# A change to a kernel

A Trainium2 kernel in raw Bass for eight cores. Each change is traced through the code before it is run; then its result is given, and at the end why.

## The inputs

The reference program's inputs, by name, type and shape, before any split over the cores:

~~~text
L0_attn_x: float32 [8, 2048, 1024]
L0_attn_time_decay: float32 [1024]
L0_attn_time_first: float32 [1024]
L0_attn_time_mix_k: float32 [1, 1, 1024]
L0_attn_time_mix_v: float32 [1, 1, 1024]
L0_attn_time_mix_r: float32 [1, 1, 1024]
L0_attn_W_k: float32 [1024, 1024]
L0_attn_W_v: float32 [1024, 1024]
L0_attn_W_r: float32 [1024, 1024]
L0_attn_W_o: float32 [1024, 1024]
L0_ffn_wqkv: float32 [2, 1024, 1536]
L0_ffn_q_scale: float32 [2, 64]
L0_ffn_k_scale: float32 [2, 64]
L0_ffn_wo: float32 [2, 512, 1024]
L0_ffn_ln_g: float32 [2, 1024]
L0_ffn_ln_b: float32 [2, 1024]
L0_ffn_w1: float32 [2, 1024, 5460]
L0_ffn_b1: float32 [2, 5460]
L0_ffn_w2: float32 [2, 2730, 1024]
L0_ffn_b2: float32 [2, 1024]
~~~

## The kernel

This version passes the check below. Parts that the changes do not touch are left out, as marked.

~~~python
import math
import numpy as np
from contextlib import ExitStack
import concourse.bass as bass
import concourse.mybir as mybir
from concourse.bass_utils import run_bass_kernel_spmd
F32 = mybir.dt.float32
BF16 = mybir.dt.bfloat16
AF = mybir.ActivationFunctionType
ALU = mybir.AluOpType
AX = mybir.AxisListType
T = 2048
D = 1024
# ... lines 14 to 22 left out
FT = 512
NF = T // FT
NT = T // 128
NPS = 4 * NF
# ... lines 27 to 74 left out
        self.sem = sem
# ... lines 76 to 78 left out
    def tick(self, *name):
        self.n += 1
        if name:
            self.table[name] = self.n
        return 1
    def at(self, *name):
        return self.table.get(name, 1) if self.dry else self.table[name]
# ... lines 86 to 92 left out
def build(nc):
# ... lines 94 to 116 left out
    with es:
        sem = lambda nm: es.enter_context(nc.semaphore(nm))
        pe_done, dve_done, act_done, pool_done = (
            Done(sem("pe_done")), Done(sem("dve_done")),
            Done(sem("act_done")), Done(sem("pool_done")))
# ... lines 122 to 152 left out
        def smw(nm):
            o, w = SMALL_OFF[nm]
            return SMW[:, o:o + w]
# ... lines 156 to 189 left out
        NU = fsb("NU", [128, CH], F32)
# ... lines 191 to 255 left out
        class Ffn:
            def __init__(self, l):
# ... lines 258 to 265 left out
                self.HB = bsb("HB", [128, CH, FT], BF16)
# ... lines 267 to 279 left out
                self.TP = [ps(f"tp{i}", 1024, BF16) for i in range(2)]
                pb.close()
        A, F = [], []
        for l in range(2):
            A.append(Attn(l))
            F.append(Ffn(l))
# ... lines 286 to 333 left out
        def out_pe(pe, g):
# ... lines 335 to 338 left out
            elif g == 13:
# ... lines 340 to 404 left out
        def qkv_pe(pe, l, n, w):
            R = A[l]
            if w == 0:
                pe.wait_ge(dve_done.sem, dve_done.at("hq", l, n, 1))
                if n == 1 and l:
                    pe.wait_ge(act_done.sem, act_done.at("gelu", 0, NF - 1, NJ - 1))
                    pe.wait_ge(dve_done.sem, dve_done.at("ys", 0, NF - 1, 3, 1))
# ... lines 412 to 414 left out
                elif n > 2:
# ... lines 416 to 426 left out
        def score_pe(pe, l, n, hp):
# ... lines 428 to 441 left out
            elif hp == 1:
# ... lines 443 to 445 left out
            elif hp == 2:
# ... lines 447 to 476 left out
        def ptr_pe(pe, l, n, hp, h):
# ... lines 478 to 483 left out
            elif u:
# ... lines 485 to 491 left out
            i.then_inc(pe_done.sem, pe_done.tick("tp", l, n, hp, h))
# ... lines 493 to 545 left out
        def attn_pe(pe, l):
            R = A[l]
            for n in range(3):
                if l == 0:
                    if n == 0:
                        pe.wait_ge(dve_done.sem, dve_done.at("dd", NPS - 1))
                    elif n == 1:
# ... lines 553 to 560 left out
                    qkv_pe(pe, l, n, w)
            pe.wait_ge(pool_done.sem, pool_done.at("qn", l, 0))
            qk_tr(pe, R.ptr()[:, 0:512], R.QKB[:, 0, 0:512])
            qk_tr(pe, R.ptr()[:, 512:1024], R.QKB[:, 0, 512:1024]
                  ).then_inc(pe_done.sem, pe_done.tick("qkt", l, 0))
            score_pe(pe, l, 0, 0)
            for n in range(NT):
                ahead = n + 2 < NT
                if ahead:
                    qkv_pe(pe, l, n + 2, 0)
                score_pe(pe, l, n, 1)
                ptr_pe(pe, l, n, 0, 0)
                if n:
                    pv_pe(pe, l, n - 1, 3)
                ptr_pe(pe, l, n, 0, 1)
                if ahead:
                    qkv_pe(pe, l, n + 2, 1)
                    qkv_pe(pe, l, n + 2, 2)
                if n:
                    ot_pe(pe, l, n - 1)
                pv_pe(pe, l, n, 0)
                ptr_pe(pe, l, n, 1, 0)
                if n:
                    wo_pe(pe, l, n - 1, 0)
                if n + 1 < NT:
                    qkt_pe(pe, l, n + 1)
                score_pe(pe, l, n, 2)
                ptr_pe(pe, l, n, 1, 1)
                if n:
                    wo_pe(pe, l, n - 1, 1)
                score_pe(pe, l, n, 3)
                ptr_pe(pe, l, n, 2, 0)
                pv_pe(pe, l, n, 1)
                ptr_pe(pe, l, n, 2, 1)
                if n + 1 < NT:
                    score_pe(pe, l, n + 1, 0)
                ptr_pe(pe, l, n, 3, 0)
                pv_pe(pe, l, n, 2)
                if n + 1 == NT:
                    zt_pe(pe, l, 0, 0)
                ptr_pe(pe, l, n, 3, 1)
            pv_pe(pe, l, NT - 1, 3)
            zt_pe(pe, l, 0, 1)
            ot_pe(pe, l, NT - 1)
            wo_pe(pe, l, NT - 1, 0)
            wo_pe(pe, l, NT - 1, 1)
        def tp(l, fb, p, half):
            if fb:
                return F[l].TP[half][:]
            return A[l].bank((0, 1, 2, 5)[2 * p + half]).bitcast(BF16)
        def zt_pe(pe, l, fb, p):
            R = F[l]
            pe.wait_ge(dve_done.sem, dve_done.at("zn", l, fb, 2 * p + 1))
            for half in range(2):
                if fb == 0:
# ... lines 616 to 623 stand in the diff
                        i = pe.transpose(
                            tp(l, fb, p, half)[:, cc * 256 + tt * 128:
                                               cc * 256 + tt * 128 + 128],
                            R.ZN[:, 2 * p + tt, c * 128:c * 128 + 128], cbf("ident"))
                i.then_inc(pe_done.sem, pe_done.tick("zt", l, fb, p, half))
# ... lines 629 to 635 stand in the diff
                        pe.wait_ge(dve_done.sem, dve_done.at("ya", l, NT - 1, 1))
                    if fb == 0 and j % 4 == 0:
                        pe.wait_ge(w1_in[l][j // 4], 16)
                    if fb or j >= 2:
                        pe.wait_ge(dve_done.sem,
                                   dve_done.at("hact", l, fb, j - 2) if j >= 2
                                   else dve_done.at("hact", l, fb - 1, NJ - 2 + j))
                    for bank, s_ in ((R.BG[jp], 2 * j + 1), (R.BA[jp], 2 * j)):
                        for kc in range(CH):
                            i = pe.matmul(bank[:],
                                          R.W1G[j // 4][:, kc, s_ % 8 * 128:
                                                        s_ % 8 * 128 + 128],
                                          R.HB[:, kc, :], start=(kc == 0),
                                          stop=(kc == CH - 1))
                        i.then_inc(pe_done.sem,
                                   pe_done.tick("w1g" if s_ % 2 else "w1a", l, fb, j))
                if fb == 0:
                    pe.wait_ge(w2_in[l], 96)
                for tc in range(4):
                    if l == 0 and fb == NF - 1 and tc == 3:
                        pe.wait_ge(act_done.sem, act_done.at("gelu", 0, fb, NJ - 2))
                        for n in range(3):
                            hq_pe(pe, 1, n)
                        pe.wait_ge(wa_in[1], 16)
                        for w in range(3):
                            qkv_pe(pe, 1, 0, w)
                    for half in range(2):
                        first = tc == 0 and half == 0
                        if first:
                            pe.wait_ge(dve_done.sem, dve_done.at("hact", l, fb, NJ - 3))
                            if fb:
                                pe.wait_ge(dve_done.sem, dve_done.at("ys", l, fb - 1, 3, 0))
                        elif fb or tc:
                            pe.wait_ge(dve_done.sem,
                                       dve_done.at("ys", l, fb, tc - 1, half) if tc
                                       else dve_done.at("ys", l, fb - 1, 3, 1))
                        for j in range(NJ):
                            if first and j >= NJ - 2:
                                pe.wait_ge(dve_done.sem, dve_done.at("hact", l, fb, j))
                            i = pe.matmul(R.BY[half][:],
                                          R.HACT[:, j, tc * 128:tc * 128 + 128],
# ... lines 677 to 684 stand in the diff
                    v.wait_ge(dve_done.sem, dve_done.n)
                v.bn_stats(BS[:, 6 * h:6 * h + 6], srcs[h]
                           ).then_inc(dve_done.sem, dve_done.tick())
            v.wait_ge(dve_done.sem, dve_done.n)
            v.bn_aggr(MV, BS[:]).then_inc(dve_done.sem, dve_done.tick(*name))
        def ln1_v(v, t):
            v.wait_ge(*xsem(t))
            stats_v(v, BS1, MV1[:, t, 0:2],
                    [xsrc(t)[:, 0:512], xsrc(t)[:, 512:1024]], "m1", t)
        def ln2_v(v, g):
            v.wait_ge(pe_done.sem, pe_done.at("o", g, 1))
            if g >= 2:
                v.wait_ge(act_done.sem, act_done.at("x1", g - 2))
            stats_v(v, BS2, MV2[:, g % 2, 0:2], [po(g)[:, 0:512], po(g)[:, 512:1024]],
                    "m2", g)
        def z_v(v, g):
            v.wait_ge(xb_in[g % 2], 16 * (g // 2 + 1))
            v.wait_ge(act_done.sem, act_done.at("r2", g))
            if g >= 2:
                v.wait_ge(act_done.sem, act_done.at("y0", g - 2))
                v.wait_ge(y0_out[g % 2], 16 * (g // 2))
            else:
                v.wait_ge(act_done.sem, act_done.at("h", 4 + g))
            for h in range(2):
                hs = slice(512 * h, 512 * h + 512)
                v.scalar_tensor_tensor(Z[:, g % 2, hs], po(g)[:, hs], MV2[:, g % 2, 2:3],
                                       XB[:, g % 2, hs], ALU.mult, ALU.add
                                       ).then_inc(dve_done.sem, dve_done.tick("z", g, h))
        def dx_v(v, b):
            v.wait_ge(act_done.sem, act_done.at("ht", 4 * b + 3))
            if b:
                v.wait_ge(pool_done.sem, pool_done.at("hc", b))
                v.wait_ge(act_done.sem, act_done.at("sc", 2, b - 1))
            for q in range(2):
                cs = slice(4 * q, 4 * q + 4)
                v.tensor_tensor(DX[:, cs, :], H[:, b % 2, cs, 2:FT + 2],
                                H[:, b % 2, cs, 1:FT + 1], ALU.subtract
                                ).then_inc(dve_done.sem, dve_done.tick("dx", b, q))
        def mix_v(v, m, b):
            X = (XK, XV, XR)[m]
            if b:
                v.wait_ge(act_done.sem, act_done.at("sc", m, b))
            else:
                v.wait_ge(dve_done.sem, dve_done.at("dx", 0, 0))
                for c in range(CH // 2):
                    v.tensor_scalar(X[:, c, :], DX[:, c, :], TM[:, m, c:c + 1], None,
                                    ALU.mult
                                    ).then_inc(dve_done.sem, dve_done.tick("sv0", m))
            for q in range(2):
                cs = slice(4 * q, 4 * q + 4)
                if b == 0:
                    if q:
                        v.wait_ge(act_done.sem, act_done.at("sc", m, 0))
                    else:
                        v.wait_ge(dve_done.sem, dve_done.at("sv0", m))
# ... lines 740 to 742 left out
        def decay_v(v, ps):
            p = ps % 4
            for j in range(2):
# ... lines 746 to 750 left out
                v.tensor_tensor_scan(PP[:, j, 1:FT + 1],
                                     smw("w")[:, oc:oc + 1].to_broadcast([128, FT]),
# ... lines 753 to 766 left out
            for j in range(2):
                oc = 2 * p + j
                v.tensor_scalar(E1[:, j, :], DD[:, j, :], smw("w")[:, oc:oc + 1], 0.0,
                                ALU.add, ALU.min
                                ).then_inc(dve_done.sem, dve_done.tick("d1", ps, j))
            for j in range(2):
                oc = 2 * p + j
                v.tensor_scalar(DP[:, j, :], DD[:, j, :], smw("w")[:, oc:oc + 1], 0.0,
# ... lines 775 to 830 left out
        def rwkv_v(v):
            v.wait_ge(smw_in, 16)
            v.tensor_scalar(NU[:], smw("u"), -1.0, None, ALU.mult
                            ).then_inc(dve_done.sem, dve_done.tick("nu"))
            for m, nm in enumerate(("tmk", "tmv", "tmr")):
                v.tensor_scalar(TM[:, m, :], smw(nm), 1.0, None, ALU.subtract
# ... lines 837 to 882 left out
        def rope_v(v, l, n, w):
# ... lines 884 to 890 left out
            if w == 0:
                if l and n == 0:
                    v.wait_ge(pe_done.sem, pe_done.at("w2", 0, NF - 1, 3, 1))
# ... lines 894 to 927 left out
        def pt_v(v, l, n, hp):
# ... lines 929 to 931 left out
            v.wait_ge(pe_done.sem, pe_done.at("tp", l, n, hp, 1))
# ... lines 933 to 954 left out
            v.wait_ge(pe_done.sem, pe_done.at("wo", l, n, half))
            yr = R.YR[:, n % 3, half * 512:half * 512 + 512]
            v.tensor_tensor(yr, yr, R.wo(half), ALU.add
                            ).then_inc(dve_done.sem, dve_done.tick("ya", l, n, half))
        def attn_v(v, l):
            for n in range(3):
                if l == 0 or n == 2:
                    hq_v(v, l, n)
                if n < 2:
                    rope_v(v, l, n, 0)
                    rope_v(v, l, n, 1)
                    ss_v(v, l, n)
            max_v(v, l, 0, 0)
            for n in range(NT):
                ahead = n + 2 < NT
                if ahead:
                    rope_v(v, l, n + 2, 0)
                max_v(v, l, n, 1)
                if n + 3 < NT:
                    hqh_v(v, l, n + 3, 0)
                if n:
                    on_v(v, l, n - 1)
                pt_v(v, l, n, 0)
                if ahead:
                    rope_v(v, l, n + 2, 1)
                else:
                    zs_v(v, l, 0, n + 2 - NT)
                if n:
                    ya_v(v, l, n - 1, 0)
                max_v(v, l, n, 2)
                if n + 3 < NT:
                    hqh_v(v, l, n + 3, 1)
                if n:
                    ya_v(v, l, n - 1, 1)
                pt_v(v, l, n, 1)
                max_v(v, l, n, 3)
                pt_v(v, l, n, 2)
                if ahead:
                    ss_v(v, l, n + 2)
                if not ahead:
                    zn_v(v, l, 0, n + 2 - NT)
                if n + 1 < NT:
                    max_v(v, l, n + 1, 0)
                else:
                    hb_v(v, l, 0, 0)
                pt_v(v, l, n, 3)
            on_v(v, l, NT - 1)
            hb_v(v, l, 0, 1)
            ya_v(v, l, NT - 1, 0)
            ya_v(v, l, NT - 1, 1)
        def lnstat_v(v, R, src, k, *name):
            for h in range(2):
                v.wait_ge(dve_done.sem, dve_done.n)
                v.bn_stats(R.BS[:, k, 6 * h:6 * h + 6], src[:, 512 * h:512 * h + 512]
                           ).then_inc(dve_done.sem, dve_done.tick())
# ... lines 1010 to 1018 stand in the diff
            R = F[l]
            v.wait_ge(act_done.sem, act_done.at("zr", l, fb, p))
            if fb:
                v.wait_ge(pe_done.sem, pe_done.at("zt", l, fb - 1, p, 1))
            for k in range(2):
                v.wait_ge(dve_done.sem, dve_done.n)
                v.tensor_scalar(R.ZN[:, 2 * p + k, :], R.YL[:, k, :],
                                R.MV[:, k, 0:1], R.MV[:, k, 2:3],
                                ALU.subtract, ALU.mult
                                ).then_inc(dve_done.sem,
                                           dve_done.tick("zn", l, fb, 2 * p + k))
        def hb_v(v, l, fb, p):
            R = F[l]
            for half in range(2):
                v.wait_ge(pe_done.sem, pe_done.at("zt", l, fb, p, half))
                for cc in range(4):
                    c = half * 4 + cc
                    v.wait_ge(dve_done.sem, dve_done.n)
                    v.tensor_scalar(R.HB[:, c, p * 256:p * 256 + 256],
                                    tp(l, fb, p, half)[:, cc * 256:cc * 256 + 256],
                                    smw(f"lng{l}")[:, c:c + 1],
                                    smw(f"lnb{l}")[:, c:c + 1], ALU.mult, ALU.add
                                    ).then_inc(dve_done.sem,
                                               dve_done.tick("hb", l, fb, p, half))
        def ffn_v(v, l):
            R = F[l]
            for fb in range(NF):
                for j in range(NJ):
                    jp = j % 2
                    v.wait_ge(pe_done.sem, pe_done.at("w1a", l, fb, j))
                    v.wait_ge(act_done.sem, act_done.at("gelu", l, fb, j))
                    v.wait_ge(dve_done.sem, dve_done.n)
                    v.scalar_tensor_tensor(R.HACT[:, j, :], R.BA[jp][:],
                                           smw(f"b1i{l}")[:, 2 * j:2 * j + 1],
# ... lines 1053 to 1062 stand in the diff
                        v.wait_ge(pe_done.sem, pe_done.at("w2", l, fb, tc, half))
                        v.wait_ge(pool_done.sem, pool_done.at("yb2", l, n))
                        v.wait_ge(dve_done.sem, dve_done.n)
                        ys = R.YS[:, n % 3, half * 512:half * 512 + 512]
                        v.tensor_tensor(ys, ys, R.BY[half][:], ALU.add
                                        ).then_inc(dve_done.sem,
                                                   dve_done.tick("ys", l, fb, tc, half))
                    if l == 0 and fb == NF - 1 and tc == 2:
                        hq_v(v, 1, 0)
# ... lines 1072 to 1079 stand in the diff
                        v.tensor_scalar(R.YS[:, n % 3, :], R.YS[:, n % 3, :],
                                        R.MV[:, 2 + n % 2, 0:1],
                                        R.MV[:, 2 + n % 2, 2:3],
                                        ALU.subtract, ALU.mult
                                        ).then_inc(dve_done.sem,
                                                   dve_done.tick("fn", n))
        def rstd1_s(s, MV, ready, *name):
            s.wait_ge(dve_done.sem, ready)
            s.activation(MV[:, 2:3], MV[:, 1:2], AF.Ln, bias=smw("eps")
                         ).then_inc(act_done.sem, act_done.tick())
            s.wait_ge(act_done.sem, act_done.n)
            s.activation(MV[:, 2:3], MV[:, 2:3], AF.Exp, scale=-0.5
                         ).then_inc(act_done.sem, act_done.tick(*name))
        def h_s(s, t):
            rstd1_s(s, MV1[:, t, :], dve_done.at("m1", t), "r1", t)
            s.wait_ge(pool_done.sem, pool_done.at("n1", t))
            if t >= 2:
                s.wait_ge(pe_done.sem, pe_done.at("tr", t - 2))
            s.activation(HT[:, t % 2, :], xsrc(t), AF.Identity,
                         bias=MV1[:, t, 3:4], scale=MV1[:, t, 2:3]
                         ).then_inc(act_done.sem, act_done.tick("h", t))
        def ht_s(s, t):
            b, tc = t // 4, t % 4
            s.wait_ge(pe_done.sem, pe_done.at("tr", t))
            if b >= 2 and tc == 0:
                s.wait_ge(dve_done.sem, dve_done.at("mix", 2, b - 2))
                s.wait_ge(pool_done.sem, pool_done.at("hc", b - 1))
            s.activation(H[:, b % 2, :, 2 + tc * 128:2 + tc * 128 + 128],
                         rot(rot_t(t)).bitcast(BF16).rearrange("p (c n) -> p c n", c=CH),
                         AF.Copy).then_inc(act_done.sem, act_done.tick("ht", t))
        def sc_s(s, m, b):
            X = (XK, XV, XR)[m]
            if b:
                s.wait_ge(pe_done.sem, pe_done.at("kvr"[m], 4 * b - 1, 1))
            for c in range(0 if b else CH // 2, CH):
                s.wait_ge(dve_done.sem, dve_done.at("dx", b, c // 4))
                s.activation(X[:, c, :], DX[:, c, :], AF.Copy, scale=TM[:, m, c:c + 1]
                             ).then_inc(act_done.sem, act_done.tick("sc", m, b))
        def vr_s(s, ps):
            k = ps % 2
            if ps >= 2:
                s.wait_ge(dve_done.sem, dve_done.at("nm", ps - 2))
            for j in range(2):
                s.wait_ge(pe_done.sem, pe_done.at("v", ps, j))
                s.activation(VT[:, k, j, :], rot(rot_v(ps, j)), AF.Copy
                             ).then_inc(act_done.sem, act_done.tick("vt", ps, j))
            if ps >= 2:
                s.wait_ge(dve_done.sem, dve_done.at("wk", ps - 2))
            for j in range(2):
                s.wait_ge(pe_done.sem, pe_done.at("r", ps, j))
                s.activation(RG[:, k, j, :], rot(rot_r(ps, j)), AF.Sigmoid
                             ).then_inc(act_done.sem, act_done.tick("rg", ps, j))
        def sg_s(s, ps):
            p, k = ps % 4, ps % 2
            s.wait_ge(dve_done.sem, dve_done.at("dd", ps))
            for j in range(2):
                oc = 2 * p + j
                s.activation(SG[:, k, j, :], DD[:, j, :], AF.Sigmoid,
                             bias=NU[:, oc:oc + 1]
                             ).then_inc(act_done.sem, act_done.tick("sg", ps, j))
        def e_s(s, ps):
# ... lines 1141 to 1146 left out
            s.activation(E2[:], DP[:], AF.Exp, scale=-1.0
                         ).then_inc(act_done.sem, act_done.tick("e2", ps))
        def rq_s(s, ps):
            s.wait_ge(dve_done.sem, dve_done.at("qd", ps))
            s.activation(QD[:], QD[:], AF.Ln, bias=smw("one9")
# ... lines 1152 to 1155 left out
            s.activation(RQ[:], QD[:], AF.Exp, scale=-1.0
                         ).then_inc(act_done.sem, act_done.tick("rq", ps))
        def y0_s(s, g):
# ... lines 1159 to 1162 left out
            s.activation(ZJ[:], Z[:, g % 2, :], AF.Square, bias=MV3[:, g % 2, 0:1],
# ... lines 1164 to 1166 left out
            s.activation(MV3[:, g % 2, 2:3], MV3[:, g % 2, 1:2], AF.Ln,
                         scale=1.0 / D, bias=smw("eps")
                         ).then_inc(act_done.sem, act_done.tick("l3", g))
            s.wait_ge(act_done.sem, act_done.at("l3", g))
            s.activation(MV3[:, g % 2, 2:3], MV3[:, g % 2, 2:3], AF.Exp, scale=-0.5
# ... lines 1172 to 1174 left out
            s.activation(X1T[:, g % 2, :], Z[:, g % 2, :], AF.Identity,
                         bias=MV2[:, g % 2, 3:4]
# ... lines 1177 to 1179 left out
            s.activation(Z[:, g % 2, :], Z[:, g % 2, :], AF.Identity,
                         bias=MV3[:, g % 2, 3:4], scale=MV3[:, g % 2, 2:3]
# ... lines 1182 to 1222 left out
        def sq_s(s, l, n, w):
            R = A[l]
            s.wait_ge(pe_done.sem, pe_done.at("g" + "qkv"[w], l, n))
            if l and n == 0 and w == 0:
                s.wait_ge(pe_done.sem, pe_done.at("w2", 0, NF - 1, 3, 1))
# ... lines 1228 to 1236 left out
        def rn_s(s, l, n):
# ... lines 1238 to 1244 left out
            s.activation(R.RN[:, n % 4, :], R.RN[:, n % 4, :], AF.Exp, scale=-0.5
# ... lines 1246 to 1261 left out
        def ex_s(s, l, n, hp, h):
# ... lines 1263 to 1266 left out
            if h == 0:
                s.wait_ge(dve_done.sem, dve_done.at("nb", l, n, hp))
                if u >= 2:
                    s.wait_ge(pe_done.sem, pe_done.at("tp", l, (u - 2) // 4, (u - 2) % 4, 1))
# ... lines 1271 to 1274 left out
            s.activation(R.PRB[:, u % 2, h, 0:nk], S[:, 640 * h:640 * h + nk],
                         AF.Exp, bias=R.MX[:, u % 2, h:h + 1],
                         accum_out=R.SM[:, n % 2, 2 * hp + h:2 * hp + h + 1]
                         ).then_inc(act_done.sem, act_done.tick("ex", l, n, hp, h))
        def pt_s(s, l, n, hp):
# ... lines 1280 to 1282 left out
            s.wait_ge(pe_done.sem, pe_done.at("tp", l, n, hp, 0))
            if u >= 2:
                s.wait_ge(pe_done.sem, pe_done.at("pv", l, (u - 2) // 4, (u - 2) % 4))
            s.activation(R.PTB[:, u % 2, 0, 0:nk], R.ptr()[:, 0:nk], AF.Copy
                         ).then_inc(act_done.sem, act_done.tick("pt", l, n, hp, 0))
        def of_s(s, l, n):
            R = A[l]
            s.wait_ge(pe_done.sem, pe_done.at("ot", l, n))
            if n >= 2:
                s.wait_ge(pe_done.sem, pe_done.at("wo", l, n - 2, 1))
            s.activation(R.OF[:, n % 2, :, :],
                         R.ptr()[:, 0:512].rearrange("p (c n) -> p c n", c=4), AF.Copy
                         ).then_inc(act_done.sem, act_done.tick("of", l, n))
        def attn_s(s, l):
            for n in range(2):
                sq_s(s, l, n, 0)
                sq_s(s, l, n, 1)
                vr_s2(s, l, n)
                rn_s(s, l, n)
            qz_s(s, l, 0)
            kr_s(s, l, 0)
            for n in range(NT):
                ahead = n + 2 < NT
                ex_s(s, l, n, 0, 0)
                ex_s(s, l, n, 0, 1)
                if ahead:
                    sq_s(s, l, n + 2, 0)
                pt_s(s, l, n, 0)
                if ahead:
                    sq_s(s, l, n + 2, 1)
                ex_s(s, l, n, 1, 0)
                if n:
                    of_s(s, l, n - 1)
                if ahead:
                    vr_s2(s, l, n + 2)
                ex_s(s, l, n, 1, 1)
                pt_s(s, l, n, 1)
                if n + 1 < NT:
                    qz_s(s, l, n + 1)
                    kr_s(s, l, n + 1)
                ex_s(s, l, n, 2, 0)
                ex_s(s, l, n, 2, 1)
                if not ahead:
                    p = n + 2 - NT
                    rstd_s(s, F[l], 0, 2, dve_done.at("zv", l, 0, 2 * p + 1),
                           "zr", l, 0, p)
                pt_s(s, l, n, 2)
                ex_s(s, l, n, 3, 0)
                ex_s(s, l, n, 3, 1)
                if ahead:
                    rn_s(s, l, n + 2)
                pt_s(s, l, n, 3)
            of_s(s, l, NT - 1)
        def rstd_s(s, R, k, w, ready, *name):
            s.wait_ge(dve_done.sem, ready)
            s.wait_ge(act_done.sem, act_done.n)
            s.activation(R.MV[:, k:k + w, 2:3], R.MV[:, k:k + w, 1:2], AF.Ln,
                         bias=smw("eps")).then_inc(act_done.sem, act_done.tick())
# ... lines 1341 to 1346 stand in the diff
                for j in range(NJ):
                    jp = j % 2
                    s.wait_ge(pe_done.sem, pe_done.at("w1g", l, fb, j))
                    if fb or j >= 2:
                        s.wait_ge(dve_done.sem,
                                  dve_done.at("hact", l, fb, j - 2) if j >= 2
                                  else dve_done.at("hact", l, fb - 1, NJ - 2 + j))
                    s.wait_ge(act_done.sem, act_done.n)
                    s.activation(R.GE[:, jp, :], R.BG[jp][:], AF.Gelu,
# ... lines 1356 to 1368 stand in the diff
                            ).then_inc(pool_done.sem, pool_done.tick(*name))
        def nz_g(g, q):
            g.wait_ge(dve_done.sem, dve_done.at("m1", q))
            g.wait_ge(pool_done.sem, pool_done.at("n2", q))
            if q >= 2:
                g.wait_ge(act_done.sem, act_done.at("y0", q - 2))
            g.tensor_tensor(MV3[:, q % 2, 0:1], MV2[:, q % 2, 3:4], MV1[:, q, 0:1],
                            ALU.subtract
                            ).then_inc(pool_done.sem, pool_done.tick("nz", q))
        def n3_g(g, q):
            g.wait_ge(act_done.sem, act_done.at("r3", q))
            g.tensor_tensor(MV3[:, q % 2, 3:4], MV3[:, q % 2, 0:1], MV3[:, q % 2, 2:3],
                            ALU.mult
                            ).then_inc(pool_done.sem, pool_done.tick("n3", q))
        def n1_g(g, t):
            if t >= 2:
                g.wait_ge(act_done.sem, act_done.at("h", t - 2))
            negmean_g(g, MV1[:, t, :], act_done.at("r1", t), "n1", t)
        def carry_g(g, ps):
            p = ps % 4
            cs = slice(2 * p, 2 * p + 2)
            if ps:
                g.wait_ge(dve_done.sem, dve_done.at("dd", ps - 1))
            g.tensor_copy(PP[:, :, 0:1], CPP[:, cs].unsqueeze(2)
                          ).then_inc(pool_done.sem, pool_done.tick("pi", ps))
            g.wait_ge(dve_done.sem, dve_done.at("pp", ps, 1))
            g.wait_ge(pool_done.sem, pool_done.at("pi", ps))
            g.tensor_copy(CPP[:, cs].unsqueeze(2), PP[:, :, FT:FT + 1]
                          ).then_inc(pool_done.sem, pool_done.tick("po", ps))
            if ps:
                g.wait_ge(dve_done.sem, dve_done.at("nm", ps - 1))
            g.tensor_copy(BB[:, :, 1:2], CBB[:, cs].unsqueeze(2)
                          ).then_inc(pool_done.sem, pool_done.tick("bi", ps))
            g.tensor_copy(AA[:, :, 1:2], CAA[:, cs].unsqueeze(2)
                          ).then_inc(pool_done.sem, pool_done.tick("ai", ps))
        def carry2_g(g, ps):
            cs = slice(2 * (ps % 4), 2 * (ps % 4) + 2)
            g.wait_ge(dve_done.sem, dve_done.at("bb", ps, 1))
            g.wait_ge(pool_done.sem, pool_done.at("ai", ps))
            g.tensor_copy(CBB[:, cs].unsqueeze(2), BB[:, :, FT + 1:FT + 2]
                          ).then_inc(pool_done.sem, pool_done.tick("bq", ps))
            g.wait_ge(dve_done.sem, dve_done.at("aa", ps, 1))
            g.tensor_copy(CAA[:, cs].unsqueeze(2), AA[:, :, FT + 1:FT + 2]
                          ).then_inc(pool_done.sem, pool_done.tick("bo", ps))
        def half_g(g, W, src, done, h):
            if h == 0 and W is WK:
                g.wait_ge(xb_in[1], 16)
            g.dma_start(out=W[:, :, 512 * h:512 * h + 512],
                        in_=src.rearrange("(c p) o -> p c o", p=128)
                        [:, :, 512 * h:512 * h + 512]).then_inc(done[h], 16)
        def front_g(g):
            g.dma_start(out=CBF[:], in_=cstbf_h[:, 0:ncres]).then_inc(cbf_in, 16)
            g.memset(QD[0:1, :, :], 0.0).then_inc(pool_done.sem, pool_done.tick("zrow"))
            g.memset(CPP[:], -1.0e38).then_inc(pool_done.sem, pool_done.tick())
            g.memset(CBB[:], 0.0).then_inc(pool_done.sem, pool_done.tick())
# ... lines 1424 to 1441 left out
            for ps in range(NPS + 6):
# ... lines 1443 to 1461 left out
                elif ps == NPS:
                    g.wait_ge(pe_done.sem, pe_done.at("r", NPS - 1, 1))
                    g.wait_ge(dve_done.sem, dve_done.at("mix", 2, NF - 1))
                    wa_g(g, 0)
                elif ps == NPS + 1:
# ... lines 1467 to 1470 left out
                elif ps <= NPS + 3:
# ... lines 1472 to 1534 left out
        def attn_g(g, l):
            R = A[l]
            if l:
                for n in range(4):
                    yt_g(g, l, n)
                g.wait_ge(pe_done.sem, pe_done.at("w2", 0, NF - 1, 3, 1))
# ... lines 1541 to 1568 left out
        def w1_g(g, l, i):
            je = min(4 * i + 4, NJ)
            g.dma_start(out=F[l].W1G[i][:],
# ... lines 1572 to 1574 left out
        def yb2_g(g, l, n):
            R = F[l]
# ... lines 1577 to 1579 left out
        def fo_g(g, m):
            R = F[1]
# ... lines 1582 to 1586 left out
        def ffn_g(g, l):
            R = F[l]
# ... lines 1589 to 1597 left out
            for n in range(4 * NF):
                if l == 0 and n == 4 * NF - 4:
                    g.wait_ge(pe_done.sem, pe_done.at("w1a", 0, NF - 1, NJ - 1))
# ... lines 1601 to 1603 left out
                if n + 2 < 4 * NF:
                    yb2_g(g, l, n + 2)
            if l == 1:
                fo_g(g, 4 * NF - 1)
# ... lines 1608 to 1663 left out
        def attn_y(y, l):
            R = A[l]
            if l:
                y.wait_ge(pe_done.sem, pe_done.at("w2", 0, NF - 1, 3, 1))
                wait_stores(y, yf_out[0], 4 * NF)
            for n in range(3):
                yr_y(y, l, n)
            for n in range(NT):
                if n % 4 == 3 and n // 4 + 2 < NF:
                    rt_y(y, l, n // 4 + 2)
                if n == NT - 3:
                    yl_y(y, l, 0, 0, 2)
                elif n == NT - 2:
                    yl_y(y, l, 0, 2, 4)
                y.wait_ge(dve_done.sem, dve_done.at("ya", l, n, 1))
                y.dma_start(out=yb_h[1 + n * 128:1 + n * 128 + 128, :],
                            in_=R.YR[:, n % 3, :]
                            ).then_inc(ya_out[l][n % 3], 16)
                if n + 3 < NT:
                    yr_y(y, l, n + 3)
        def yl_y(y, l, fb, t0=0, t1=4):
            R = F[l]
            for tc in range(t0, t1):
                n = 4 * fb + tc
                r0 = n * 128
                if n == 0:
                    y.wait_ge(zero_out, 32)
                    y.wait_ge(dve_done.sem, dve_done.at("t2", l, NT - 1, 1))
                if fb == 0:
                    y.wait_ge(ya_out[l][n % 3], 16 * (n // 3 + 1))
                if n >= 2:
                    y.wait_ge(dve_done.sem, dve_done.at(
                        "zn", l, fb if tc >= 2 else fb - 1, (tc - 2) % 4))
                y.dma_start(out=R.YL[:, tc % 2, 0:512],
                            in_=yb_h[1 + r0:1 + r0 + 128, 0:512]
                            ).then_inc(yl_in[l][tc % 2], 16)
                y.dma_start(out=R.YL[:, tc % 2, 512:1024],
                            in_=yb_h[r0:r0 + 128, 512:1024]
                            ).then_inc(yl_in[l][tc % 2], 16)
        def ys_y(y, l, n):
            R = F[l]
            if n >= 3:
                y.wait_ge(yf_out[l][n % 3], 16 * (n // 3))
            y.dma_start(out=R.YS[:, n % 3, :], in_=yb_h[1 + n * 128:1 + n * 128 + 128, :]
                        ).then_inc(ys_in[l][n % 3], 16)
            if l == 1:
                if n >= 2:
                    y.wait_ge(pool_done.sem, pool_done.at("fo", n - 2))
                y.dma_start(out=R.X1[:, n % 2, :], in_=x1_h[n * 128:n * 128 + 128, :]
                            ).then_inc(x1_in[n % 2], 16)
        def ffn_y(y, l):
            R = F[l]
            y.wait_ge(pe_done.sem, pe_done.at("wo", l, NT - 1, 1))
            wait_stores(y, ya_out[l], 4 * NF)
            y.dma_start(out=R.B2[:], in_=b2r_h[l:l + 1, :].to_broadcast([128, D])
                        ).then_inc(b2_in[l], 16)
            ys_y(y, l, 0)
# ... lines 1721 to 1731 stand in the diff
                                    in_=R.YS[:, n % 3, :]
                                    ).then_inc(yf_out[l][n % 3], 16)
                        if n == 4 * NF - 4:
                            y.wait_ge(pe_done.sem, pe_done.at("w1a", 0, NF - 1, NJ - 1))
                            tables_y(y, 1)
                    else:
                        y.wait_ge(pool_done.sem, pool_done.at("fo", n))
                        y.dma_start(out=out_h[n * 128:n * 128 + 128, :],
                                    in_=R.YS[:, n % 3, :]
                                    ).then_inc(yf_out[l][n % 3], 16)
            if l == 1:
                wait_stores(y, yf_out[1], 4 * NF)
        def tensor_program(pe):
            rwkv_pe(pe)
            for l in range(2):
                attn_pe(pe, l)
                ffn_pe(pe, l)
        def vector_program(v):
            rwkv_v(v)
            for l in range(2):
                attn_v(v, l)
                ffn_v(v, l)
        def scalar_program(s):
            rwkv_s(s)
            for l in range(2):
                attn_s(s, l)
                ffn_s(s, l)
        def gpsimd_program(g):
            front_g(g)
            for l in range(2):
                attn_g(g, l)
                ffn_g(g, l)
        def sync_program(y):
            front_y(y)
            for l in range(2):
                attn_y(y, l)
                ffn_y(y, l)
        dry = Dry()
        for program in (tensor_program, vector_program, scalar_program,
                        gpsimd_program, sync_program):
            program(dry)
        for e in ENGINES:
            e.n = 0
            e.dry = False
        with nc.Block() as block:
            block.tensor(tensor_program)
            block.vector(vector_program)
            block.scalar(scalar_program)
            block.gpsimd(gpsimd_program)
            block.sync(sync_program)
    return nc
SMALL_SEGS = [("eps", 1), ("one9", 1),
              ("w", 8), ("u", 8), ("tmk", 8), ("tmv", 8), ("tmr", 8),
              ("lng0", 8), ("lnb0", 8), ("lng1", 8), ("lnb1", 8),
              ("b1i0", NSLOT), ("b1i1", NSLOT)]
# ... lines 1787 to 1794 left out
def _small_params(inp):
# ... lines 1796 to 1806 left out
    for l in range(2):
        put(f"lng{l}", _feat(inp["L0_ffn_ln_g"][l]))
        put(f"lnb{l}", _feat(inp["L0_ffn_ln_b"][l]))
# ... lines 1810 to 1818 left out
def _prep_weights(inp):
# ... lines 1820 to 1825 left out
    qs, ks = inp["L0_ffn_q_scale"], inp["L0_ffn_k_scale"]
    d["qks"] = np.ascontiguousarray(
        np.concatenate([qs, ks, np.roll(qs, 32, 1), np.roll(ks, 32, 1)], 1),
# ... lines 1829 to 1861 left out
~~~

## The check

Each version is built for the chip and then run in the instruction-level simulator with its race detector on. The run must end, and the outputs must be finite and agree with the reference within bounds. A version can fail by a data race, a semaphore race, a deadlock, NaN or inf, wrong values, a read of memory that it has not written, or a refusal by the build. The simulator fills memory that was never written with NaN and refuses most reads of bytes that still belong to an earlier tile.

## Change 1, to the kernel above

~~~diff
--- before.py
+++ after.py
@@ -616,8 +616,8 @@
                     pe.wait_ge(act_done.sem,
                                act_done.at("ex", l, NT - 1, 3 if p and half else 2, 1))
                 elif fb > 1 or p:
-                    pe.wait_ge(dve_done.sem,
-                               dve_done.at("hb", l, fb if p else fb - 1, 1 - p, half))
+                    pe.wait_ge(act_done.sem,
+                               act_done.at("hb", l, fb if p else fb - 1, 1 - p, half))
                 for tt in range(2):
                     for cc in range(4):
                         c = half * 4 + cc
@@ -629,7 +629,10 @@
         def ffn_pe(pe, l):
             R = F[l]
             for fb in range(NF):
-                pe.wait_ge(dve_done.sem, dve_done.at("hb", l, fb, 1, 1))
+                if fb:
+                    pe.wait_ge(act_done.sem, act_done.at("hb", l, fb, 1, 1))
+                else:
+                    pe.wait_ge(dve_done.sem, dve_done.at("hb", l, 0, 1, 1))
                 for j in range(NJ):
                     jp = j % 2
                     if fb == 0 and j == 1:
@@ -677,8 +680,8 @@
                                           R.W2P[:, j, half * 512:half * 512 + 512],
                                           start=(j == 0), stop=(j == NJ - 1))
                         i.then_inc(pe_done.sem, pe_done.tick("w2", l, fb, tc, half))
-                    if tc < 2 and fb + 1 < NF:
-                        zt_pe(pe, l, fb + 1, tc)
+                    if tc in (0, 2) and fb + 1 < NF:
+                        zt_pe(pe, l, fb + 1, tc // 2)
         def stats_v(v, BS, MV, srcs, *name):
             for h in range(2):
                 if dve_done.n:
@@ -1010,9 +1013,9 @@
             v.wait_ge(dve_done.sem, dve_done.n)
             v.bn_aggr(R.MV[:, k, 0:2], R.BS[:, k, :]
                       ).then_inc(dve_done.sem, dve_done.tick(*name))
-        def zs_v(v, l, fb, p):
+        def zs_v(v, l, fb, p, ks=(0, 1)):
             R = F[l]
-            for k in range(2):
+            for k in ks:
                 v.wait_ge(yl_in[l][k], 32 * (2 * fb + p + 1))
                 lnstat_v(v, R, R.YL[:, k, :], k, "zv", l, fb, 2 * p + k)
         def zn_v(v, l, fb, p):
@@ -1053,10 +1056,10 @@
                                            R.GE[:, jp, :], ALU.add, ALU.mult
                                            ).then_inc(dve_done.sem,
                                                       dve_done.tick("hact", l, fb, j))
-                    if fb + 1 < NF and j in (7, 15):
-                        zs_v(v, l, fb + 1, j // 8)
-                    if fb + 1 < NF and j in (9, 17):
-                        zn_v(v, l, fb + 1, j // 8 - 1)
+                    if fb + 1 < NF and j in (13, 15):
+                        zs_v(v, l, fb + 1, 0, (j // 2 - 6,))
+                if fb + 1 < NF:
+                    zn_v(v, l, fb + 1, 0)
                 for tc in range(4):
                     n = 4 * fb + tc
                     for half in range(2):
@@ -1072,8 +1075,11 @@
                         hq_v(v, 1, 1)
                     if l == 1:
                         lnstat_v(v, R, R.YS[:, n % 3, :], 2 + n % 2, "fv", n)
-                    if tc < 2 and fb + 1 < NF:
-                        hb_v(v, l, fb + 1, tc)
+                    if fb + 1 < NF:
+                        if tc == 0:
+                            zs_v(v, l, fb + 1, 1)
+                        elif tc == 1:
+                            zn_v(v, l, fb + 1, 1)
                     if l == 1:
                         v.wait_ge(act_done.sem, act_done.at("fr", n))
                         v.wait_ge(dve_done.sem, dve_done.n)
@@ -1341,6 +1347,18 @@
             s.wait_ge(act_done.sem, act_done.n)
             s.activation(R.MV[:, k:k + w, 2:3], R.MV[:, k:k + w, 2:3], AF.Exp,
                          scale=-0.5).then_inc(act_done.sem, act_done.tick(*name))
+        def hb_s(s, l, fb, p):
+            R = F[l]
+            for half in range(2):
+                s.wait_ge(pe_done.sem, pe_done.at("zt", l, fb, p, half))
+                for cc in range(4):
+                    c = half * 4 + cc
+                    s.activation(R.HB[:, c, p * 256:p * 256 + 256],
+                                 tp(l, fb, p, half)[:, cc * 256:cc * 256 + 256],
+                                 AF.Identity, scale=smw(f"lng{l}")[:, c:c + 1],
+                                 bias=smw(f"lnb{l}")[:, c:c + 1]
+                                 ).then_inc(act_done.sem,
+                                            act_done.tick("hb", l, fb, p, half))
         def ffn_s(s, l):
             R = F[l]
             for fb in range(NF):
@@ -1356,13 +1374,20 @@
                                  bias=smw(f"b1i{l}")[:, 2 * j + 1:2 * j + 2]
                                  ).then_inc(act_done.sem,
                                             act_done.tick("gelu", l, fb, j))
-                    if fb + 1 < NF and j in (7, 15):
-                        p = j // 8
-                        rstd_s(s, R, 0, 2, dve_done.at("zv", l, fb + 1, 2 * p + 1),
-                               "zr", l, fb + 1, p)
-                for tc in range(4 if l == 1 else 0):
+                if fb + 1 < NF:
+                    rstd_s(s, R, 0, 2, dve_done.at("zv", l, fb + 1, 1),
+                           "zr", l, fb + 1, 0)
+                for tc in range(4):
                     n = 4 * fb + tc
-                    rstd_s(s, R, 2 + n % 2, 1, dve_done.at("fv", n), "fr", n)
+                    if l == 1:
+                        rstd_s(s, R, 2 + n % 2, 1, dve_done.at("fv", n), "fr", n)
+                    if fb + 1 < NF:
+                        if tc == 0:
+                            hb_s(s, l, fb + 1, 0)
+                            rstd_s(s, R, 0, 2, dve_done.at("zv", l, fb + 1, 3),
+                                   "zr", l, fb + 1, 1)
+                        elif tc == 2:
+                            hb_s(s, l, fb + 1, 1)
         def negmean_g(g, MV, ready, *name):
             g.wait_ge(act_done.sem, ready)
             g.tensor_scalar(MV[:, 3:4], MV[:, 0:1], MV[:, 2:3], -1.0, ALU.mult, ALU.mult
@@ -1721,11 +1746,13 @@
             ys_y(y, l, 1)
             for fb in range(NF):
                 if fb + 1 < NF:
-                    yl_y(y, l, fb + 1)
+                    yl_y(y, l, fb + 1, 0, 2)
                 for tc in range(4):
                     n = 4 * fb + tc
                     if n + 2 < 4 * NF:
                         ys_y(y, l, n + 2)
+                    if tc == 0 and fb + 1 < NF:
+                        yl_y(y, l, fb + 1, 2, 4)
                     if l == 0:
                         y.wait_ge(dve_done.sem, dve_done.at("ys", l, fb, tc, 1))
                         y.dma_start(out=ya_h[1 + n * 128:1 + n * 128 + 128, :],
~~~

### Trace

1. Hunks in order.
 - `zt_pe`: the reuse wait on the transpose bank moves from `dve_done` to `act_done`, name "hb".
 - `ffn_pe` head: `fb` > 0 waits "hb" on `act_done`; `fb` = 0 stays on `dve_done`.
 - `ffn_pe` tail: `zt_pe` for the next block runs after tc 0 and 2 instead of 0 and 1.
 - `zs_v`: gains `ks`.
 - `ffn_v` j loop: statistics of half p=0 split over j=13 and j=15; `zn_v` p=0 after the loop.
 - `ffn_v` tc loop: `hb_v` goes; `zs_v` p=1 at tc 0, `zn_v` p=1 at tc 1, both before the `fr` wait and the `fn` write.
 - `hb_s`: new, ScalarE reads TP and writes HB.
 - `ffn_s`: "zr" moves after the gelu loop; `hb_s` and the second "zr" enter the tc loop.
 - `ffn_y`: `yl_y` is split: tiles 0, 1 before the tc loop, tiles 2, 3 inside tc 0, after `ys_y(n + 2)`.

2. Sizes. T = 2048, so NT = 16, NF = 4, and each layer's FFN has four blocks of four token tiles, n = 0..15.

3. `zt_pe` names. Callers with fb ≥ 1 are fb = 1..3. For p=1 the name is ("hb", l, fb, 0, half), ticked by `hb_s(l, fb, 0)`. For p=0 and fb > 1 it is ("hb", l, fb-1, 1, half), first ("hb", l, 1, 1, half). No fb = 0 name is asked of `act_done`. The four cc ticks share a name, so the table keeps the last one, and ScalarE is strict FIFO. The bank-reuse wait therefore covers all four reads.

4. `ffn_pe` head. For fb = 0, `attn_v` still calls `hb_v(v, l, 0, 0/1)`, which ticks `dve_done`. For fb = 1..3, `hb_s(…, 1)` at tc 2 of the block before ticks `act_done`, after the p=0 half on the same queue.

5. Does `hb_s` overwrite HB while w1 matmuls of block fb still read it? It waits `pe_done.at("zt", l, fb, p, half)`; those transposes follow the w1 loop on PE, and the Trainium skill's TensorE page states matmuls start and complete in program order. Those HB reads are complete by then.

6. Operands of `hb_s`: Identity ACTIVATE, scale and bias as [128,1] pointers, PSUM in, SBUF out. The ScalarE page allows both pointer operands and PSUM reads. The arithmetic, x·g + b, equals the old multiply-add.

7. MV and YL reuse. The p=1 statistics write `R.MV[:, k, 0:2]` after `zn_v` p=0 on the same engine, with `v.wait_ge(dve_done.sem, dve_done.n)` between. The p=1 rstd writes column 2 after waiting on "zv" index 3, a later DVE tick than zn 0 and 1. YL slots are refilled by `yl_y` for tc 2, 3 only after `dve_done.at("zn", l, fb, 0)` and 1. Counts: `yl_in[l][k]` gains 32 per tile, the wait is 32·(2fb+p+1), so for block 1, p=1, it is 96: tiles of block 0 give 64 and block 1 p=0 gives 96.

8. Correction to that count: with fb the callee's argument, block 1 p=0 is 32·(2+0+1) = 96 and block 1 p=1 is 128. Each equals the full total issued to that slot by then, so no partial increment can satisfy it.

9. Can the j-loop statistics stall? `zs_v(v, l, fb + 1, 0, (j // 2 - 6,))`: j=13 gives k=0, j=15 gives k=1. Sync issues tiles 0 and 1 ahead of the tc loop, waiting zn (l, fb, 2) and 3, ticked a block earlier or in attention. These arrive.

10. Queue order in layer 0, block 0. DVE: zn p=0, tc 0 ys, zs p=1, tc 1 ys, zn p=1. Sync at tc 0: `ys_y(y, 0, 2)` needs no store wait for n = 2 (`if n >= 3`), and `if l == 1` skips the X1 load; then `yl_y(…, 2, 4)` needs zn 0, 1 only. ScalarE: zr p=0, then hb p=0 waits zt p=0, which PE runs after w2 tc 0, then zr p=1. PE zt p=1 after tc 2 needs zn index 3 and hb p=0. No loop closes here. Middle block fb=1: `ys_y(y, 0, 6)` waits `yf_out[0][0]` at 32, the store of n=3, already issued. The last block has no next block, so the added calls drop out.

11. Layer 1, block 0: does the same order work? Sync, tc = 0, n = 0, runs `ys_y(y, 1, 2)` first. With `l == 1` and its argument 2, it executes `y.wait_ge(pool_done.sem, pool_done.at("fo", n - 2))`, that is ("fo", 0), before loading X1. Only after that does sync reach the new line `yl_y(y, l, fb + 1, 2, 4)`.

12. Who provides ("fo", 0)? `fo_g` on Pool, body left out. The printed names fix its role: sync stores `R.YS[:, n % 3, :]` to `out_h` after only "fo" n, and DVE writes the normalised YS in place with tick ("fn", n). For the output to contain the normalised value, "fo" n must come after "fn" n. So ("fo", 0) follows ("fn", 0).

13. When does DVE issue ("fn", 0)? At tc 0 its order is: ys halves, `lnstat_v … "fv", n`, then `zs_v(v, l, fb + 1, 1)`, then `v.wait_ge(act_done.sem, act_done.at("fr", n))`, then the `fn` tensor_scalar. The `zs_v` p=1 call starts with `v.wait_ge(yl_in[1][0], 128)` for block 1. Tile 2 of block 1 supplies the increments from 96 to 128.

14. That tile's DMAs are the `yl_y` of step 11, behind sync's wait for ("fo", 0). The ring is: sync waits Pool "fo" 0; Pool waits DVE "fn" 0; DVE is held at `yl_in` 128; that needs sync. Could another queue issue the tile? `yl_y` for block 1 is called only in `ffn_y`, so none does. Before the diff all four tiles were requested ahead of the tc loop, where no "fo" wait of this block precedes them.

15. Other queues do not release it. ScalarE gets past "fr" 0 and hb p=0, then sits at zr p=1 waiting "zv" 3. PE goes on to tc 1 and tc 2, at most as far as zt p=1, which waits zn 3. All of them end up waiting behind DVE.

16. Weighing. Layer 0 runs through with hb moved to ScalarE ordered by the waits quoted, and no race stands out earlier. In layer 1, block 0, tc 0, the circular wait holds on every schedule, as each queue executes its waits in order. The only unseen link is the "fn" wait inside `fo_g`, which the in-place store path makes necessary. The forecast is a deadlock in layer 1's FFN.

Verdict before the run: it deadlocks (chance of passing: 3 in 100).

### Result

The version deadlocked.

~~~text
DeadlockException: Deadlock detected!
simulate(): machine quiescent with 5 timeline(s) still parked — deadlock:
  Core 0: DVE waits for SP, SP waits for PL, PL waits for DVE.
  Core 0: DVE is stuck at I-16378 (EventSemaphore, just before kernel.py:1011): yl10_in (Sem172) is 96 and must be >= 128. SP I-21955 (DMACopy, kernel.py:1722) would add 16, but comes 3 instructions after I-21952, where SP is stuck; 9 more instructions would add to it.
  Core 0: SP is stuck at I-21952 (EventSemaphore, just before kernel.py:1737): pool_done (Sem103) is 295 and must be >= 296. PL I-21447 (TensorTensor, kernel.py:1609) would add 1, but comes 1 instruction after I-21446, where PL is stuck; 28 more instructions would add to it.
  Core 0: PL is stuck at I-21446 (EventSemaphore, just before kernel.py:1609): dve_done (Sem101) is 1429 and must be >= 1436. DVE I-16380 (BNStats, kernel.py:1011) would add 1, but comes 2 instructions after I-16378, where DVE is stuck; 196 more instructions would add to it.
  Core 0: PE is stuck at I-10600 (EventSemaphore, just before kernel.py:678): dve_done (Sem101) is 1429 and must be >= 1437. DVE I-16380 (BNStats, kernel.py:1011) would add 1, but comes 2 instructions after I-16378, where DVE is stuck; 196 more instructions would add to it.
  Core 0: ACT is stuck at I-20119 (EventSemaphore, just before kernel.py:1345): dve_done (Sem101) is 1429 and must be >= 1435. DVE I-16380 (BNStats, kernel.py:1011) would add 1, but comes 2 instructions after I-16378, where DVE is stuck; 196 more instructions would add to it.
~~~

## Trying a fix

Steps 11 to 14 found this ring: DVE waits for `yl10_in` 128 (at 96), SP for `pool_done` 296 (at 295), and Pool for `dve_done` 1436 (at 1429). The repair is to issue tiles 2 and 3 before `ys_y` takes its "fo" wait; swapping the calls does so in every block.

~~~diff
--- before.py
+++ after.py
@@ -1750,8 +1750,8 @@
                 for tc in range(4):
                     n = 4 * fb + tc
+                    if tc == 0 and fb + 1 < NF:
+                        yl_y(y, l, fb + 1, 2, 4)
                     if n + 2 < 4 * NF:
                         ys_y(y, l, n + 2)
-                    if tc == 0 and fb + 1 < NF:
-                        yl_y(y, l, fb + 1, 2, 4)
                     if l == 0:
                         y.wait_ge(dve_done.sem, dve_done.at("ys", l, fb, tc, 1))
~~~

The moved `yl_y` waits only for "zn" 0 and 1 of the next block, which DVE issues before its tc loop and which need no "fo" of this block. `yl_in` then reaches 128, so "zs", "fn" and "fo" follow. No count changes. `ys_y` for tile 2 now starts after the w1 loop; a left-out Pool wait on it or a race in the unreached `hb_s` path is the remaining risk, and looks small. Chance of passing: 88 in 100.

The patched version passed the check.

The pass confirms that issuing tiles 2 and 3 first breaks the ring, and the check found no second fault; the patched version was not run on a chip. The patch cures the fault. It gives up early issue of the `ys_y` load for tile 2 of a block, now behind "zn" 0 and 1. The forecast's "unreached `hb_s` path" is false: layer 0 had run it, and ACT was already past its first half in layer 1.

## Why change 1 failed

A wait on an in-order queue holds everything behind it, so no wait may stand ahead of a load if its own release needs the consumer of that load. The printed waits and the reported wait of Pool decide this, since the body of `fo_g` is left out, and the debugging page of the Trainium skill lists an unsatisfiable set of semaphore waits as a cause of hangs; a chip would hang too. Before the change, `yl_y` asked for all four tiles ahead of the tc loop, where no "fo" wait of the same block preceded them.

The trace in hindsight. Steps 11 to 14 decided it, by following "fo" 0 from sync through Pool to DVE's `yl_in` wait.

Step 7 is false in "for block 1, p=1, it is 96": that is the p=0 value, as its own closing words count. Step 8 corrects it to 128.

Step 15's bound for PE, "at most as far as zt p=1", holds but is loose. That call comes after tc 2, and the w2 matmuls of tc 2 first need "ys" of tc 1, which DVE never reaches.

Step 12 inferred the left-out body of `fo_g`; Pool's reported wait on `dve_done` supports it, and so does the pass of the patched version, which changes only the order of the two calls on sync.

To carry over. When DMA loads are moved later on an in-order queue, list every wait that now stands ahead of them, in each layer's branch, and check that none needs work which the consumer of those loads issues only afterwards.
